# Ordering between TensorE and VectorE on the double-buffered window-sum PSUM banks in the scheduled GNN rounds

A Trainium2 kernel in raw Bass, reviewed for correctness before it was run.

## The reference

~~~python
import numpy as np
import jax
import jax.numpy as jnp
def _softmax(x, axis=-1):
    return jax.nn.softmax(x, axis=axis)
def _gelu(x):
    return jax.nn.gelu(x, approximate=True)
def _silu(x):
    return jax.nn.silu(x)
def _sigmoid(x):
    return jax.nn.sigmoid(x)
def _layernorm(x, axis=-1, eps=1e-05):
    m = jnp.mean(x, axis=axis, keepdims=True)
    v = jnp.var(x, axis=axis, keepdims=True)
    return (x - m) / jnp.sqrt(v + eps)
def _scatter_add(tgt, idx, src, axis=0):
    return tgt.at[idx].add(src)
def _segment_sum(src, seg, n):
    return jax.ops.segment_sum(src, seg, n)
kernel_name = 'mk_gnn_resnorm_d1_gnn_r8_328efe'
def setup_inputs(seed: int=0):
    np.random.seed(seed)
    _w = jnp.asarray
    def _rec_inputs():
        import jax
        import jax.numpy as jnp
        _gk = jax.random.key(seed)
        x = -0.000202 + 1 * jax.random.normal(jax.random.fold_in(_gk, 1), (12500, 128), jnp.float32)
        src = jax.random.randint(jax.random.fold_in(_gk, 2), (400000,), 0, 12500, jnp.int32)
        dst = jax.random.randint(jax.random.fold_in(_gk, 3), (400000,), 0, 12500, jnp.int32)
        _o = jnp.argsort(dst, stable=True)
        src = src[_o]
        dst = dst[_o]
        edge_attr_64 = 0.000189758 + 1.00013 * jax.random.normal(jax.random.fold_in(_gk, 11), (400000, 64), jnp.float32)
        return (x, src, dst, edge_attr_64)
    x, src, dst, edge_attr_64 = _rec_inputs()
    def _L0_gnn_setup():
        import jax, jax.numpy as jnp
        import numpy as np
        N_NODES = 6250
        N_EDGES = 100000
        NODE_DIM = 128
        EDGE_DIM = 64
        HID = 64
        LN_EPS = 1e-05
        def _mlp2(h, W1, b1, W2, b2):
            return jax.nn.silu(h @ W1 + b1) @ W2 + b2
        key = jax.random.key(seed)
        ks = jax.random.split(key, 24)
        s = 0.05
        def rn(k, shape):
            return jax.random.normal(k, shape, dtype=jnp.float32) * s
        inp = {'x': jax.random.normal(ks[0], (N_NODES, NODE_DIM), dtype=jnp.float32), 'edge_index': jax.random.randint(ks[1], (2, N_EDGES), 0, N_NODES, dtype=jnp.int32), 'edge_attr': jax.random.normal(ks[2], (N_EDGES, EDGE_DIM), dtype=jnp.float32), 'node_W1': rn(ks[3], (NODE_DIM, HID)), 'node_b1': jnp.zeros((HID,), jnp.float32), 'node_W2': rn(ks[4], (HID, HID)), 'node_b2': jnp.zeros((HID,), jnp.float32), 'edge_W1': rn(ks[5], (EDGE_DIM, HID)), 'edge_b1': jnp.zeros((HID,), jnp.float32), 'edge_W2': rn(ks[6], (HID, HID)), 'edge_b2': jnp.zeros((HID,), jnp.float32), 'msg_W1': rn(ks[7], (3 * HID, HID)), 'msg_b1': jnp.zeros((HID,), jnp.float32), 'msg_W2': rn(ks[8], (HID, HID)), 'msg_b2': jnp.zeros((HID,), jnp.float32), 'upd_W1': rn(ks[9], (NODE_DIM + HID, HID)), 'upd_b1': jnp.zeros((HID,), jnp.float32), 'upd_W2': rn(ks[10], (HID, NODE_DIM)), 'upd_b2': jnp.zeros((NODE_DIM,), jnp.float32), 'ln_g': jnp.ones((NODE_DIM,), jnp.float32), 'ln_b': jnp.zeros((NODE_DIM,), jnp.float32)}
        return inp
    _L0_gnn_all = _L0_gnn_setup()
    _L0_gnn_in = {k: v for k, v in _L0_gnn_all.items() if k in ('node_W1', 'node_b1', 'node_W2', 'node_b2', 'edge_W1', 'edge_b1', 'edge_W2', 'edge_b2', 'msg_W1', 'msg_b1', 'msg_W2', 'msg_b2', 'upd_W1', 'upd_b1', 'upd_W2', 'upd_b2', 'ln_g', 'ln_b')}
    del _L0_gnn_all
    return {'x': x, 'src': src, 'dst': dst, 'edge_attr_64': edge_attr_64, 'L0_gnn_node_W1': _L0_gnn_in['node_W1'], 'L0_gnn_node_b1': _L0_gnn_in['node_b1'], 'L0_gnn_node_W2': _L0_gnn_in['node_W2'], 'L0_gnn_node_b2': _L0_gnn_in['node_b2'], 'L0_gnn_edge_W1': _L0_gnn_in['edge_W1'], 'L0_gnn_edge_b1': _L0_gnn_in['edge_b1'], 'L0_gnn_edge_W2': _L0_gnn_in['edge_W2'], 'L0_gnn_edge_b2': _L0_gnn_in['edge_b2'], 'L0_gnn_msg_W1': _L0_gnn_in['msg_W1'], 'L0_gnn_msg_b1': _L0_gnn_in['msg_b1'], 'L0_gnn_msg_W2': _L0_gnn_in['msg_W2'], 'L0_gnn_msg_b2': _L0_gnn_in['msg_b2'], 'L0_gnn_upd_W1': _L0_gnn_in['upd_W1'], 'L0_gnn_upd_b1': _L0_gnn_in['upd_b1'], 'L0_gnn_upd_W2': _L0_gnn_in['upd_W2'], 'L0_gnn_upd_b2': _L0_gnn_in['upd_b2'], 'L0_gnn_ln_g': _L0_gnn_in['ln_g'], 'L0_gnn_ln_b': _L0_gnn_in['ln_b']}
def reference(x, src, dst, edge_attr_64, L0_gnn_node_W1, L0_gnn_node_b1, L0_gnn_node_W2, L0_gnn_node_b2, L0_gnn_edge_W1, L0_gnn_edge_b1, L0_gnn_edge_W2, L0_gnn_edge_b2, L0_gnn_msg_W1, L0_gnn_msg_b1, L0_gnn_msg_W2, L0_gnn_msg_b2, L0_gnn_upd_W1, L0_gnn_upd_b1, L0_gnn_upd_W2, L0_gnn_upd_b2, L0_gnn_ln_g, L0_gnn_ln_b):
    import jax
    import jax.numpy as jnp
    def _L0_gnn_ref(x, edge_index, edge_attr, node_W1, node_b1, node_W2, node_b2, edge_W1, edge_b1, edge_W2, edge_b2, msg_W1, msg_b1, msg_W2, msg_b2, upd_W1, upd_b1, upd_W2, upd_b2, ln_g, ln_b):
        import jax, jax.numpy as jnp
        import numpy as np
        N_NODES = 6250
        N_EDGES = 100000
        NODE_DIM = 128
        EDGE_DIM = 64
        HID = 64
        LN_EPS = 1e-05
        def _mlp2(h, W1, b1, W2, b2):
            return jax.nn.silu(h @ W1 + b1) @ W2 + b2
        num_nodes = x.shape[0]
        src = edge_index[0]
        dst = edge_index[1]
        h_nodes = _mlp2(x, node_W1, node_b1, node_W2, node_b2)
        h_edges = _mlp2(edge_attr, edge_W1, edge_b1, edge_W2, edge_b2)
        msg_in = jnp.concatenate([h_nodes[dst], h_nodes[src], h_edges], axis=-1)
        msgs = _mlp2(msg_in, msg_W1, msg_b1, msg_W2, msg_b2)
        agg_sum = jax.ops.segment_sum(msgs, dst, num_segments=num_nodes)
        counts = jax.ops.segment_sum(jnp.ones((msgs.shape[0],), msgs.dtype), dst, num_segments=num_nodes)
        agg = agg_sum / jnp.maximum(counts, 1.0)[:, None]
        upd = _mlp2(jnp.concatenate([x, agg], axis=-1), upd_W1, upd_b1, upd_W2, upd_b2)
        out = x + upd
        mu = jnp.mean(out, axis=-1, keepdims=True)
        var = jnp.mean(jnp.square(out - mu), axis=-1, keepdims=True)
        out = (out - mu) * jax.lax.rsqrt(var + LN_EPS) * ln_g + ln_b
        return out
    edge_index = jnp.stack([src, dst])
    x = _layernorm(x + _L0_gnn_ref(x, edge_index, edge_attr_64, L0_gnn_node_W1, L0_gnn_node_b1, L0_gnn_node_W2, L0_gnn_node_b2, L0_gnn_edge_W1, L0_gnn_edge_b1, L0_gnn_edge_W2, L0_gnn_edge_b2, L0_gnn_msg_W1, L0_gnn_msg_b1, L0_gnn_msg_W2, L0_gnn_msg_b2, L0_gnn_upd_W1, L0_gnn_upd_b1, L0_gnn_upd_W2, L0_gnn_upd_b2, L0_gnn_ln_g, L0_gnn_ln_b), axis=-1)
    return x
_drawn_inputs = setup_inputs
def setup_inputs(seed=0):
    import zlib
    import numpy as np
    out = dict(_drawn_inputs(seed))
    spreads = {'L0_gnn_node_b1': (0.0, 2.0),
     'L0_gnn_node_b2': (0.0, 2.0),
     'L0_gnn_edge_b1': (0.0, 2.0),
     'L0_gnn_edge_b2': (0.0, 2.0),
     'L0_gnn_msg_b1': (0.0, 2.0),
     'L0_gnn_msg_b2': (0.0, 2.0),
     'L0_gnn_upd_b1': (0.0, 2.0),
     'L0_gnn_upd_b2': (0.0, 2.0),
     'L0_gnn_ln_g': (1.0, 0.2),
     'L0_gnn_ln_b': (0.0, 0.1)}
    factors = {'edge_attr_64': 8.0,
     'L0_gnn_node_W1': 8.0,
     'L0_gnn_node_W2': 8.0,
     'L0_gnn_edge_W1': 8.0,
     'L0_gnn_edge_W2': 8.0,
     'L0_gnn_msg_W1': 8.0,
     'L0_gnn_msg_W2': 8.0}
    for name, (base, spread) in spreads.items():
        noise = np.random.default_rng([zlib.crc32(name.encode()), seed]).standard_normal(out[name].shape)
        drawn = base * np.exp(spread * noise) if base else spread * noise
        out[name] = jnp.asarray(drawn.astype(out[name].dtype))
    for name, factor in factors.items():
        out[name] = (out[name] * factor).astype(out[name].dtype)
    return out
~~~

## The kernel before

This version failed with a data race:

~~~text
PsumBankConflict: PSUM bank conflict (core 0): PE WRITE(p_sum) and the earlier DVE READ(p_sum) both use PSUM bank 4, partitions 0-31, and nothing orders them: the earlier instruction is DVE instruction #994 and engine PE is only synchronized with DVE instructions through #961. Two engines may not access one 2048-byte PSUM bank within the same 32-partition quadrant at the same time, reads included and whether or not their bytes overlap (here partitions 0-127 on DVE and 0-127 on PE): the bank is one single-ported RAM per partition and the hardware does not arbitrate. On trn2 the NEFF runs to completion and NRT reports TRAINIUM_NC_ERROR_TYPE_PSUM_COLLISION (NRT_EXEC_COMPLETED_WITH_ERR, code 1004), a colliding read can return corrupted data and a colliding Activation or DVE write is mostly dropped; measured for every pairing of a PE write, an Activation read or write and a DVE read or write in one block, clean across quadrants and across banks. Order the two with a semaphore wait, or put them on different banks. (neuron-cc's scheduler fences such pairs, in a pass concourse does not run; Tile serializes the accesses to each PSUM bank.)
Prior Instruction I-32572 : DVE TensorTensor out=[dt.float32@agg_set:R[DVE_tmp_32575][[12564, 128], [1, 64]]] in=[dt.float32@agg_set:R[DVE_tmp_32575][[12564, 128], [1, 64]], dt.float32@p_sum_set:[[1024, 128], [1, 64]]] op=AluOpType.add  update:S[sum_ok]++1
[cut]
~~~

Parts that the change does not touch are left out, as marked.

~~~python
import numpy as np
import concourse.bass as bass
import concourse.mybir as mybir
from contextlib import ExitStack
F32, I32 = mybir.dt.float32, mybir.dt.int32
ALU, ACT, AX = mybir.AluOpType, mybir.ActivationFunctionType, mybir.AxisListType
ds = bass.ds
P = 128
H = 64
D = 128
W = 64
TILES = 5
UE = TILES * P
HALF = UE // 2
ROUND = 25
CHUNKS = [5, 4, 4, 4, 4, 4]
SLOT_AT = [0, 5]
RING = 5
HOTS = 3
BRING = 9
BLAG = BRING - 1
LEAD = 5
GN = 500
GJ = 4
GP = GN // GJ
NB = 512
EPS = 1e-5
SPECIAL = [2, 4, 7, 9, 12, 14, 17, 19, 22, 24]
COLS = dict(vector=80, scalar=48)
COLBUF = 5
LEADIN = 3
HALF_AT = 13
LIST_AT = (21, 8)
LOAD = 32
AT = dict(load=0, mean=0, up=1, hidden=2, down=3, sum=4, norm1=5, affine=6, sum2=7, norm2=8,
          store=13, stored=15)
BANK = 512
# ... lines 38 to 40 left out
def program(nc, a, out, stack):
    def sb(name, shape, dt):
        return stack.enter_context(nc.sbuf_tensor(name, shape, dt))
    def ps(name, shape, dt=F32):
        return stack.enter_context(nc.psum_tensor(name, shape, dt))
    def sem(name):
        return stack.enter_context(nc.semaphore(name))
    N = a["x"].shape[0]
    E = a["edgeT"].shape[1]
    UNITS = E // UE
    GROUPS = N // GN
    ROUNDS = UNITS // ROUND
    WINDOWS = -(-N // W)
    NPAD = N + W
    assert UNITS * UE == E and ROUNDS * ROUND == UNITS and GROUPS * GN == N and ROUNDS == GROUPS
    assert sum(CHUNKS) == ROUND and LEAD + max(AT.values()) < ROUND
    PAIRS = -(-N // (2 * NB))
# ... lines 58 to 61 left out
    a_table = nc.dram_tensor("a_table", (NPAD, H), F32, kind="Internal").ap()
    b_table = nc.dram_tensor("b_table", (N, H), F32, kind="Internal").ap()
# ... lines 64 to 105 left out
    XR = 4
    SR = 3
# ... lines 108 to 149 left out
    CUT = BANK // 4
# ... lines 151 to 192 left out
    sum_mm = sem("sum_mm")
    sum_ok = sem("sum_ok")
    marks = {str(e.engine): sem(f"mark{n}") for n, e in enumerate((nc.sync, nc.gpsimd, nc.tensor, nc.scalar, nc.vector))}
    gen = {n: sem("gen_" + n) for n in ("in", "b", "hid_mm", "hid", "pre_mm", "pre", "msg", "hot", "sum", "done", "v")}
# ... lines 197 to 207 left out
    EARLY = BLAG
    FIRST = EARLY * TILES
# ... lines 210 to 233 left out
    def sync_nodes(eng):
        LAG = 3
# ... lines 236 to 353 left out
    STARTS_AT = 9
# ... lines 355 to 417 left out
            return step
        def both_ends():
            eng.wait_ge(s_ends, 2 * len(pieces))
            eng.tensor_reduce(spread[:, 0:1], ends[:, 0, :], AX.X, ALU.max).then_inc(s_v, 1)
            eng.tensor_reduce(spread[:, 1:2], ends[:, 1, :], AX.X, ALU.min).then_inc(s_v, 1)
        steps = [local_dst(n) for n in range(len(pieces))]
        steps += [piece_end(0, ALU.max, n) for n in range(len(pieces))]
        steps += [piece_end(1, ALU.min, n) for n in range(len(pieces))]
        beside = {5: [late_fold], STARTS_AT - 1: [window_starts], STARTS_AT: [window_spread], STARTS_AT + 1: steps[0:2]}
        for k in range(PAIRS):
            _, gs, n = pair_of[k]
            s = k % SR
            eng.wait_ge(s_ab, k + 1)
            if k == 0:
                eng.wait_ge(s_fcopy, 2)
            if k >= SR:
                eng.wait_ge(s_sta[s], 16 * stores(k, s))
                eng.wait_ge(s_stb[s], 16 * stores(k, s))
            rows, parts = n // GJ, gs * GJ
            eng.tensor_tensor(to_ab[0:rows, s, :, 0:parts, :].rearrange("p t q n -> p q t n"),
                              p_ab[k % 2][0:rows, 0:gs, :].rearrange("p g (j t n) -> p (g j) t n", j=GJ, t=2),
                              b_ab[0:rows, :, :].unsqueeze(1).to_broadcast([rows, parts, 2, H]), ALU.add).then_inc(s_abc, 1)
            for step in beside.get(k, []):
                step()
        for step in steps[2:] + [both_ends, schedule, marks_of_bad, constants]:
            step()
        eng.memset(u_hid[H:H + 1, :], 1.0)
        eng.wait_ge(s_bad, 1)
        eng.tensor_copy(flags[:, 0:1], p_flag)
        eng.tensor_tensor(flags[:, 1:2], p_flag, behind[:, 1:2], ALU.add).then_inc(s_flag, 1)
    def wait_alone(eng, s, value):
        eng.wait_ge(s, value)
        eng.sem_inc(marks[str(eng.engine)], 1)
    def chunk_of(i):
        c = next(c for c in range(len(CHUNKS)) if i < sum(CHUNKS[:c + 1]))
        return c, i - sum(CHUNKS[:c])
    def spot(i):
        c, at = chunk_of(i)
        return SLOT_AT[c % 2] + at
    def chunk_value(r, c, each):
        return each * ((len(CHUNKS) // 2) * r + c // 2 + 1)
    def b_slot(i):
        return i % BLAG if i < ROUND - 1 else BLAG
    def gathered(i):
        return [k for k in range(TILES) if not (i in SPECIAL and k == TILES - 1)]
    def b_value(r, i):
        each = [16 * len(gathered(j)) for j in range(ROUND) if b_slot(j) == b_slot(i)]
        so_far = [16 * len(gathered(j)) for j in range(i + 1) if b_slot(j) == b_slot(i)]
        return sum(each) * r + sum(so_far)
    def cols_value(who, r, i):
        k = SPECIAL.index(i)
        chunk = next(c for c in range(-1, i) if by(who, c + 1 + LEADIN) >= COLS[who] * (k + 1))
        return r * ROUND + chunk + 2
    def copied_columns(eng, who, copy, first, last):
        for q in range(first, last, LOAD):
            n = min(LOAD, last - q)
            _, nodes = nc.values_load_multi_w_load_instructions(
                lists[:, at_list[who] + q:at_list[who] + q + n], engines=[eng.engine], min_val=0, max_val=N - 1,
                skip_runtime_bounds_check_because="an edge's source is a node")
            of = [nT[:, ds(node, 1)] for node in nodes]
            for j in range(n):
                if j % 3 == 0:
                    for ap in of[j:j + 3]:
                        eng.lower_ap(ap)
                special, at = divmod(q + j, COLS[who])
                at += COLS["vector"] if who == "scalar" else 0
                end = copy(colbuf[:, special % COLBUF, at:at + 1], of[j])
        return end
    def list_part(who, half):
        cut = by(who, HALF_AT + LEADIN)
        return (first_cols[who], cut) if half == 0 else (cut, first_cols[who] + whole_round[who])
    def a_value(r, i):
        return 16 * ((ROUND // RING) * r + i // RING + 1)
    def choose(eng, first, body, general, steps):
        eng.wait_ge(s_flag, 1)
        outside = eng.value_load(flags[0:1, 0:1], min_val=0, max_val=2 * P)
        off_schedule = eng.value_load(flags[0:1, 1:2], min_val=0, max_val=2 * P + 1)
        with eng.If(off_schedule == 0):
            first(eng)
            body(eng, 0, None, {})
            with eng.Fori(0, GROUPS - 1) as g:
                body(eng, g + 1, g, {LEAD + at: step for at, step in steps.items()})
            for at in sorted(steps):
                steps[at](eng, GROUPS - 1, ROUNDS * ROUND + 1)
        with eng.Else():
            with eng.If(outside == 0):
                first(eng)
                with eng.Fori(0, ROUNDS) as r:
                    body(eng, r, None, {})
            with eng.Else():
                general(eng)
            with eng.Fori(0, GROUPS) as g:
                for at in sorted(steps):
                    steps[at](eng, g, None)
    def second_layer(eng, k, i):
        return eng.matmul(p_pre[:, i % 2, k * H:(k + 1) * H], comb[:, i % 2, k * P:(k + 1) * P],
                          wa_ring[:, i % RING, :], start=k == 0, stop=False)
    def source_term(eng, i, slot):
        n = len(gathered(i))
        last = eng.matmul(p_pre[:, i % 2, 0:n * H], ident[:, :],
                          b_ring[:, slot, 0:n, :].rearrange("p k n -> p (k n)"), start=False, stop=n == TILES)
        if i in SPECIAL:
            last = eng.matmul(p_pre[:, i % 2, n * H:(n + 1) * H], colbuf[:, SPECIAL.index(i) % COLBUF, :],
                              w_ab[0:H, H:2 * H], start=False, stop=True)
        return last
    def window_sums(eng, i):
        for k in range(TILES):
            last = eng.matmul(p_sum[:, i % 2, 0:W], msg[:, i % 2, k, :],
                              hot_ring[:, i % HOTS, k, :], start=k == 0, stop=k == TILES - 1)
        return last
    def scalar_message(eng, i, of):
        return eng.activation(msg[:, i % 2, :, 0:H], of, ACT.Silu)
    def scalar_hidden(eng, i, bank):
        for part in range(2):
            rows = slice(part * H, (part + 1) * H)
            last = eng.activation(comb[0:H, i % 2, part * HALF:(part + 1) * HALF], p_hid[rows, bank, 0:HALF],
                                  ACT.Silu, bias=b_e1[rows, :])
        return last
    def load_list(eng, r, half, done):
        for who in COLS:
            at, to = list_part(who, half)
            eng.dma_start(lists[:, at_list[who] + at:at_list[who] + to],
                          a["cols_" + who][ds(r * whole_round[who] + at, to - at)].unsqueeze(0)).then_inc(done, 16)
    def sync_first(eng):
        for who in COLS:
            n = first_cols[who]
            eng.dma_start(lists[:, at_list[who]:at_list[who] + n], a["cols_" + who][0:n].unsqueeze(0)).then_inc(lead_in, 16)
        load_list(eng, 0, 0, list_in[0])
        a_table_stored(eng)
    def vector_first(eng):
        eng.wait_ge(lead_in, 32)
        eng.wait_ge(s_nt, PAIRS)
        copied_columns(eng, "vector", eng.tensor_copy, 0, first_cols["vector"]).then_inc(col_ok["vector"], 1)
    def scalar_first(eng):
        eng.wait_ge(lead_in, 32)
        eng.wait_ge(s_nt, PAIRS)
        copied_columns(eng, "scalar", eng.copy, 0, first_cols["scalar"]).then_inc(col_ok["scalar"], 1)
    def sync_round(eng, r, g, steps):
        for i in range(ROUND):
            c, at = chunk_of(i)
            if at == 0:
                n = CHUNKS[c]
                first = r * (ROUND * UE) + i * UE
                here = slice(spot(i), spot(i) + n)
                wait_alone(eng, second_mm, r * ROUND + i + LEAD - CHUNKS[c - 1])
                cols = a["edgeT"][:, ds(first, n * UE)].rearrange("k (u c) -> k u c", c=UE)
                for part in range(2):
                    eng.dma_start(e_ring[part * H:(part + 1) * H, here, :], cols[:, :, part * HALF:(part + 1) * HALF])\
                       .then_inc(e_in[c % 2], 16)
                eng.dma_start(dst_ring[:, here, :].rearrange("p u c -> p (u c)"),
                              a["dst_row"][ds(first, n * UE)].partition_broadcast(H)).then_inc(d_in[c % 2], 16)
            start = eng.value_load(win_start[0:1, ds(r * ROUND + i, 1)], min_val=0, max_val=N - 1)
            wait_alone(eng, second_mm, r * ROUND + i + 1)
            eng.dma_start(wa_ring[H:P, i % RING, :], a_table[ds(start, W), :]).then_inc(a_in[i % RING], 16)
            if i in LIST_AT:
                half = LIST_AT.index(i)
                copied = r * ROUND + (HALF_AT + 1 if half == 0 else 1)
                wait_alone(eng, col_ok["vector"], copied)
                wait_alone(eng, col_ok["scalar"], copied)
                load_list(eng, r + 1 - half, half, list_in[half])
            if i in steps:
                steps[i](eng, g, None)
    def pool_gathers(eng, units):
        for u in units:
            r, i = divmod(u, ROUND)
            if u >= BLAG:
                wait_alone(eng, pre_mm, u - BLAG + 1)
            for k in gathered(i):
                eng.indirect_dma_start(b_ring[:, b_slot(i), k, :], None, b_table,
                                       bass.IndirectOffsetOnAxis(ap=src[:, u * TILES + k:u * TILES + k + 1], axis=0))\
                   .then_inc(b_in[b_slot(i)], 16)
    def hidden_mm(eng, r, i):
        c, at = chunk_of(i)
        if at == 0:
            wait_alone(eng, e_in[c % 2], chunk_value(r, c, 32))
        eng.matmul(p_hid[:, i % 2, 0:HALF], w_e1[:, :], e_ring[:, spot(i), :], start=True, stop=True)\
           .then_inc(hid_mm, 1)
    def tensor_round(eng, r, g, steps):
        hidden_mm(eng, r, 0)
        hidden_mm(eng, r, 1)
        for i in range(ROUND):
            done = r * ROUND + i + 1
            wait_alone(eng, a_in[i % RING], a_value(r, i))
            wait_alone(eng, hot_ok, done)
            eng.wait_ge(hid_ok, done)
            for k in range(TILES):
                last = second_layer(eng, k, i)
            last.then_inc(second_mm, 1)
            if i + 2 < ROUND:
                hidden_mm(eng, r, i + 2)
            if i >= 1:
                eng.wait_ge(msg_ok, done - 1)
                window_sums(eng, i - 1).then_inc(sum_mm, 1)
            wait_alone(eng, b_in[b_slot(i)], b_value(r, i))
            if i in SPECIAL:
                for who in COLS:
                    wait_alone(eng, col_ok[who], cols_value(who, r, i))
            source_term(eng, i, b_slot(i)).then_inc(pre_mm, 1)
            if i in steps:
                steps[i](eng, g, None)
        eng.wait_ge(msg_ok, r * ROUND + ROUND)
        window_sums(eng, ROUND - 1).then_inc(sum_mm, 1)
    def scalar_round(eng, r, g, steps):
        def front(i):
            eng.wait_ge(hid_mm, r * ROUND + i + 1)
            scalar_hidden(eng, i, i % 2).then_inc(hid_ok, 1)
        front(0)
        for i in range(ROUND):
            if i + 1 < ROUND:
                front(i + 1)
            if i in (0, HALF_AT):
                wait_alone(eng, list_in[i // HALF_AT], 32 * r + 32)
            copied_columns(eng, "scalar", eng.copy, by("scalar", i + LEADIN), by("scalar", i + LEADIN + 1))\
                .then_inc(col_ok["scalar"], 1)
            eng.wait_ge(pre_mm, r * ROUND + i + 1)
            scalar_message(eng, i, p_pre[:, i % 2, 0:TILES * H].rearrange("p (k n) -> p k n", n=H)).then_inc(msg_ok, 1)
            if i in steps:
                steps[i](eng, g, None)
    def vector_round(eng, r, g, steps):
        def front(i):
            c, at = chunk_of(i)
            u = r * ROUND + i
            eng.tensor_tensor(hot_ring[:, i % HOTS, :, :],
                              dst[:, ds(u * TILES, TILES)].bitcast(F32).unsqueeze(2).to_broadcast([P, TILES, W]),
                              p_iota.unsqueeze(1).to_broadcast([P, TILES, W]), ALU.is_equal)
            if at == 0:
                wait_alone(eng, d_in[c % 2], chunk_value(r, c, 16))
            eng.scalar_tensor_tensor(comb[H:P, i % 2, :], dst_ring[:, spot(i), :], win_from[:, ds(u, 1)],
                                     p_row.to_broadcast([H, UE]), ALU.subtract, ALU.is_equal).then_inc(hot_ok, 1)
        def add_sums(i):
            u = r * ROUND + i
            start = eng.value_load(win_start[0:1, ds(u, 1)], min_val=0, max_val=N - 1)
            eng.wait_ge(sum_mm, u + 1)
            window = agg[:, ds(start, W)]
            wait_alone(eng, sum_ok, u + 1)
            eng.tensor_tensor(window, window, p_sum[:, i % 2, 0:W], ALU.add).then_inc(sum_ok, 1)
        front(0)
        for i in range(ROUND):
            if i == 1:
                wait_alone(eng, second_mm, r * ROUND + 1 + LEAD)
            if i + 1 < ROUND:
                front(i + 1)
            if i in (0, HALF_AT):
                wait_alone(eng, list_in[i // HALF_AT], 32 * r + 32)
            copied_columns(eng, "vector", eng.tensor_copy, by("vector", i + LEADIN), by("vector", i + LEADIN + 1))\
                .then_inc(col_ok["vector"], 1)
            if i >= 1:
                add_sums(i - 1)
            if i in steps:
                steps[i](eng, g, r * ROUND + i + 1)
        add_sums(ROUND - 1)
    def nothing(eng):
        pass
    def up_load(eng, g, u):
        eng.dma_start(u_xT[:, :], a["xT"][:, ds(g * GN, GN)]).then_inc(s_ux, 16)
        eng.dma_start(u_x[:, :, :], a["x"][ds(g * GN, GN), :].rearrange("(p j) n -> p j n", j=GJ)).then_inc(s_ux, 16)
    def up_store(eng, g, u):
        wait_alone(eng, s_uo, g + 1)
        eng.dma_start(out[ds(g * GN, GN), :].rearrange("(p j) n -> p j n", j=GJ), o[:, :, :]).then_inc(s_out, 16)
    def up_stored(eng, g, u):
        wait_alone(eng, s_out, g * 16 + 16)
    def up_layer1(eng, g, u):
        wait_alone(eng, s_ux, g * 32 + 32)
        wait_alone(eng, s_um, g + 1)
        eng.matmul(p_up, w_ux[:, :], u_xT[:, :], start=True, stop=False)
        eng.matmul(p_up, w_ug[:, :], mean[:, :], start=False, stop=True).then_inc(s_uu, 1)
    def up_layer2(eng, g, u):
        wait_alone(eng, s_uh, g + 1)
        for j in range(GJ):
            last = eng.matmul(p_down[:, j * D:(j + 1) * D], u_hid[:, j:GN:GJ], w_u2[:, :], start=True, stop=True)
        last.then_inc(s_ud, 1)
    def up_hidden(eng, g, u):
        wait_alone(eng, s_uu, g + 1)
        eng.activation(u_hid[0:H, :], p_up, ACT.Silu, bias=b_u1[:, :]).then_inc(s_uh, 1)
    NEWTON = 3
    ROOT_GUESS = 0x5F3759DF
    MOMENTS = 5 + 3 * NEWTON
    LINKS = 7 + 2 * MOMENTS
    def link(eng, g, k, ins):
        ins.then_inc(s_uv, 1)
        wait_alone(eng, s_uv, g * LINKS + k)
    def up_mean(eng, g, u):
        cols = ds(g * GN, GN)
        if u is not None:
            wait_alone(eng, sum_ok, u)
        link(eng, g, 1, eng.tensor_scalar(p_inv, agg[H:2 * H, cols], 1.0, None, ALU.max))
        link(eng, g, 2, eng.reciprocal(p_inv, p_inv))
        eng.tensor_scalar(mean[H:H + 1, :], agg[H:H + 1, cols], 1.0, None, ALU.min)
        eng.tensor_tensor(mean[0:H, :], agg[0:H, cols], p_inv, ALU.mult).then_inc(s_um, 1)
    def moments(eng, g, k):
        for j in range(GJ):
            last = eng.bn_stats(stats[:, j, :], y[:, j, :])
        link(eng, g, k, last)
        for j in range(GJ):
            last = eng.bn_aggr(mv[:, j, :], stats[:, j, :])
        link(eng, g, k + 1, last)
        link(eng, g, k + 2, eng.tensor_scalar(var[:, :], mv[:, :, 1], EPS, None, ALU.add))
        link(eng, g, k + 3, eng.tensor_scalar(bits[:, :], var[:, :].bitcast(I32), 1, None, ALU.logical_shift_right))
        link(eng, g, k + 4, eng.tensor_scalar(rstd[:, :].bitcast(I32), bits[:, :], -1, ROOT_GUESS, ALU.mult, ALU.add))
        for n in range(NEWTON):
            m = k + 5 + 3 * n
            link(eng, g, m, eng.tensor_tensor(half[:, :], rstd[:, :], rstd[:, :], ALU.mult))
            link(eng, g, m + 1, eng.scalar_tensor_tensor(half[:, :], half[:, :], -0.5, var[:, :], ALU.mult, ALU.mult))
            link(eng, g, m + 2, eng.scalar_tensor_tensor(rstd[:, :], half[:, :], 1.5, rstd[:, :], ALU.add, ALU.mult))
    def normed(eng, to):
        for j in range(GJ):
            last = eng.tensor_scalar(to[:, j, :], y[:, j, :], mv[:, j, 0:1], rstd[:, j:j + 1], ALU.subtract, ALU.mult)
        return last
    def wide(t):
        return t[0:GP, :].unsqueeze(1).to_broadcast([GP, GJ, D])
    def up_sum(eng, g, u):
        wait_alone(eng, s_ud, g + 1)
        link(eng, g, 3, eng.tensor_tensor(y[:, :, :], p_down.rearrange("p (j n) -> p j n", n=D), u_x[:, :, :], ALU.add))
        moments(eng, g, 4)
    def up_norm1(eng, g, u):
        link(eng, g, 4 + MOMENTS, normed(eng, z))
    def up_affine(eng, g, u):
        link(eng, g, 5 + MOMENTS, eng.tensor_tensor(z[:, :, :], z[:, :, :], wide(ln_g), ALU.mult))
        link(eng, g, 6 + MOMENTS, eng.tensor_tensor(z[:, :, :], z[:, :, :], wide(ln_b), ALU.add))
    def up_sum2(eng, g, u):
        link(eng, g, 7 + MOMENTS, eng.tensor_tensor(y[:, :, :], z[:, :, :], u_x[:, :, :], ALU.add))
        moments(eng, g, 8 + MOMENTS)
    def up_norm2(eng, g, u):
        normed(eng, o).then_inc(s_uo, 1)
    sync_updates = {AT["load"]: up_load, AT["store"]: up_store, AT["stored"]: up_stored}
    tensor_updates = {AT["up"]: up_layer1, AT["down"]: up_layer2}
    scalar_updates = {AT["hidden"]: up_hidden}
    vector_updates = {AT["mean"]: up_mean, AT["sum"]: up_sum, AT["norm1"]: up_norm1, AT["affine"]: up_affine,
                      AT["sum2"]: up_sum2, AT["norm2"]: up_norm2}
    def sync_general(eng):
        with eng.Fori(0, UNITS) as u:
            wait_alone(eng, gen["done"], u + 1)
            for part in range(2):
                eng.dma_start(e_ring[part * H:(part + 1) * H, 0, :], a["edgeT"][:, ds(u * UE + part * HALF, HALF)])\
                   .then_inc(gen["in"], 16)
            eng.dma_start(src_raw[:, :], a["src"][:, ds(u * TILES, TILES)]).then_inc(gen["in"], 16)
            eng.dma_start(dst_raw[:, :], a["dst"][:, ds(u * TILES, TILES)]).then_inc(gen["in"], 16)
    def pool_general(eng):
        a_table_stored(eng)
        for u in range(EARLY):
            eng.wait_ge(b_in[b_slot(u)], 16 * len(gathered(u)))
        with eng.Fori(0, UNITS) as u:
            wait_alone(eng, gen["in"], 64 * u + 64)
            for k in range(TILES):
                eng.indirect_dma_start(b_ring[:, 0, k, :], None, b_table,
                                       bass.IndirectOffsetOnAxis(ap=src_raw[:, k:k + 1], axis=0))\
                   .then_inc(gen["b"], 16)
                eng.indirect_dma_start(a_rows[:, k, :], None, a_table,
                                       bass.IndirectOffsetOnAxis(ap=dst_raw[:, k:k + 1], axis=0))\
                   .then_inc(gen["b"], 16)
    def tensor_general(eng):
        with eng.Fori(0, UNITS) as u:
            wait_alone(eng, gen["in"], 64 * u + 64)
            eng.matmul(p_hid[:, 0, 0:HALF], w_e1[:, :], e_ring[:, 0, :], start=True, stop=True).then_inc(gen["hid_mm"], 1)
            wait_alone(eng, gen["hid"], u + 1)
            for k in range(TILES):
                last = eng.matmul(p_pre[:, 0, k * H:(k + 1) * H], comb[0:H, 0, k * P:(k + 1) * P], wa_ring[0:H, 0, :],
                                  start=True, stop=True)
            last.then_inc(gen["pre_mm"], 1)
            wait_alone(eng, gen["msg"], u + 1)
            with eng.Fori(0, WINDOWS) as k:
                wait_alone(eng, gen["hot"], u * WINDOWS + k + 1)
                window_sums(eng, 0).then_inc(gen["sum"], 1)
    def scalar_general(eng):
        with eng.Fori(0, UNITS) as u:
            wait_alone(eng, gen["hid_mm"], u + 1)
            scalar_hidden(eng, 0, 0).then_inc(gen["hid"], 1)
            wait_alone(eng, gen["pre"], u + 1)
            scalar_message(eng, 0, b_ring[:, 0, :, :]).then_inc(gen["msg"], 1)
    def vector_general(eng):
        with eng.Fori(0, UNITS) as u:
            links = u * (3 + 2 * WINDOWS)
            wait_alone(eng, gen["b"], 32 * TILES * u + 32 * TILES)
            wait_alone(eng, gen["pre_mm"], u + 1)
            rows = b_ring[:, 0, :, :]
            eng.tensor_tensor(rows, p_pre[:, 0, 0:TILES * H].rearrange("p (k n) -> p k n", n=H), rows, ALU.add)\
               .then_inc(gen["v"], 1)
            wait_alone(eng, gen["v"], links + 1)
            eng.tensor_tensor(rows, rows, a_rows[:, :, :], ALU.add).then_inc(gen["pre"], 1)
            eng.tensor_copy(dst_f[:, :], dst_raw[:, :]).then_inc(gen["v"], 1)
            eng.tensor_scalar(iota_k[:, :], iota[:, :], float(-W), None, ALU.add).then_inc(gen["v"], 1)
            wait_alone(eng, gen["v"], links + 3)
            with eng.Fori(0, WINDOWS) as k:
                here = links + 3 + 2 * k
                eng.tensor_scalar(iota_k[:, :], iota_k[:, :], float(W), None, ALU.add).then_inc(gen["v"], 1)
                wait_alone(eng, gen["v"], here + 1)
                eng.tensor_tensor(hot_ring[:, 0, :, :], dst_f[:, :].unsqueeze(2).to_broadcast([P, TILES, W]),
                                  iota_k[:, :].unsqueeze(1).to_broadcast([P, TILES, W]), ALU.is_equal)\
                   .then_inc(gen["hot"], 1)
                wait_alone(eng, gen["sum"], u * WINDOWS + k + 1)
                window = agg[:, ds(k * W, W)]
                eng.tensor_tensor(window, window, p_sum[:, 0, 0:W], ALU.add).then_inc(gen["v"], 1)
                wait_alone(eng, gen["v"], here + 2)
            eng.sem_inc(gen["done"], 1)
    with nc.Block() as block:
        @block.sync
        def _(eng):
            sync_nodes(eng)
            choose(eng, sync_first, sync_round, sync_general, sync_updates)
            eng.wait_ge(s_out, 16 * GROUPS)
        @block.gpsimd
# ... lines 819 to 843 left out
        def _(eng):
            vector_nodes(eng)
            eng.sem_inc(sum_ok, 1)
            eng.sem_inc(gen["done"], 1)
            eng.wait_ge(s_pool, 5)
# ... lines 849 to 866 left out
def kernel(**inputs):
# ... lines 868 to 871 left out
    aps = {k[3:]: nc.dram_tensor(k, t.shape, mybir.dt.from_np(t.dtype), kind="ExternalInput").ap()
           for k, t in arrays.items()}
    out = nc.dram_tensor("out", inputs["x"].shape, F32, kind="ExternalOutput").ap()
# ... lines 875 to 878 left out
~~~

## The change

Each round handles 25 units of edges. TensorE sums a unit's messages into one of two `p_sum` banks, and VectorE adds that bank into a sliding window of `agg`. Inside the loop, the wait on `hot_ok` already places a bank's next write after VectorE's earlier read of it. The last unit is summed after the loop, so the change makes TensorE wait there on `sum_ok` until the bank's previous sums have been added.

~~~diff
--- before.py
+++ after.py
@@ -614,8 +614,9 @@
                     wait_alone(eng, col_ok[who], cols_value(who, r, i))
             source_term(eng, i, b_slot(i)).then_inc(pre_mm, 1)
             if i in steps:
                 steps[i](eng, g, None)
+        wait_alone(eng, sum_ok, r * ROUND + ROUND - 1)
         eng.wait_ge(msg_ok, r * ROUND + ROUND)
         window_sums(eng, ROUND - 1).then_inc(sum_mm, 1)
     def scalar_round(eng, r, g, steps):
         def front(i):
~~~

## The check

The check is the build for the chip, then a run in the instruction-level simulator with its race detector on. The run must end, and the outputs must be finite and agree with the reference within bounds. The ways it can end:

A. it passes
B. a data race: two accesses to the same memory (SBUF, PSUM or DRAM) that nothing orders, a PSUM bank conflict among them
C. a semaphore race: a wait that different increments can meet, or an increment or clear that is not ordered with a wait and can change what the wait sees
D. deadlock or hang: instructions wait on each other for ever, whether the build finds the cycle, the simulator stops, or the run times out
E. NaN or inf turns up in an output or on the way
F. wrong values: finite, but they differ from the reference by more than the check allows
G. a read of memory that was never written or still holds another tile's data, or an access out of bounds
H. the build refuses the kernel: no space, an operand or instruction that the hardware rules do not allow, or a check of the builder such as low-precision accumulation
I. the chip stops the program with an error

## The review, before the run

**The reported conflict.** Per round, PE writes `p_sum[:, i % 2, 0:W]` and DVE reads it in `add_sums(i)`. In iteration i DVE runs `front(i+1)`, then the column copies, then `add_sums(i-1)`.

Inside the loop PE waits for `hot_ok >= r*25+i+1`, which is `front(i)`. DVE issues that in iteration i-1, after `add_sums(i-3)`. PE then writes `window_sums(i-1)`, and `add_sums(i-3)` was the last reader of that bank. This is covered.

The tail `window_sums(24)` has no later `hot_ok` wait. Its bank was last read by `add_sums(22)`, which follows `front(24)` and about 32 copies. That matches #961 against #994 in the report. The PSUM page of the Trainium skill counts a read against a write in one bank and quadrant as a collision, so an ordering is required.

**The new wait's value.** `sum_ok` starts at 1 through `eng.sem_inc(sum_ok, 1)`. `add_sums(u)` waits for u+1 and raises it to u+2. For u = 25r+22 the result is 25r+24, exactly `r * ROUND + ROUND - 1`. One less would still race.

Waiting for 25r+26 would hang, because `add_sums(24)` needs the very sums PE is about to write.

**Deadlock.** `add_sums(22)` needs `sum_mm >= 25r+23`, which comes from `window_sums(22)`, issued at PE iteration 23. DVE's work before it needs nothing PE issues after the new wait. No cycle.

**Semaphore order.** Every `sum_ok` increment is made by DVE, and each is chained by `wait_alone(eng, sum_ok, u + 1)`. The count is monotone and never cleared. `sum_ok` may already be 25r+25 when PE waits, which is harmless under >=.

**Round boundary with odd ROUND.** Units 24 and 0 share bank 0.
- `window_sums(0)` of the next round follows `hot_ok` of `front(1)`, which follows `add_sums(24)`: safe.
- `window_sums(1)` follows `add_sums(23)`; `window_sums(2)` follows `front(3)`, hence `add_sums(0)`: safe.
- `hot_ring` slot 0 holds units 24 and 0. `front(0)` comes after `add_sums(24)`, which waited for `sum_mm`: safe.
- `comb`: `front(2)` is held by `second_mm >= 25r+6`, and the others by the preceding `add_sums`: safe.

**Other PSUM banks.**
- `p_hid`: `hidden_mm(i+2)` follows the wait on `hid_ok` for unit i: safe.
- `p_pre`: `hid_ok(i)` comes after `scalar_message(i-2)` on ACT: safe.
- `msg`: `pre_mm(i)` comes after `window_sums(i-1)`: safe.

**Rings.**
- `b_ring`: reuse is at least 8 units apart, with `pre_mm >= u-7`: safe.
- `colbuf`: a slot is rewritten about 7 units after its read, and DVE then knows `source_term(i-2)` is done: safe.
- `lists`: halves are reloaded only after `col_ok` reaches 25r+14 or 25r+1, which matches the copies: safe.

**Update steps, first run in round 1.** The failing version stopped in round 0, so these were not reached there.
- `s_uv`: 2 + 1 + 14 + 1 + 2 + 1 + 14 = 35 = `LINKS`.
- The chain `s_um`, `s_uu`, `s_uh`, `s_ud`, `s_uo`, `s_out` orders `p_inv`, `p_up`, `p_down`, `u_x`, `mean` and `o` across groups.
- `up_mean` waits for 25r+6, which is `add_sums` of the unit just finished; the final group uses 626: right.
- The steps follow one another over iterations 5 to 20, with no engine waiting on a later step.

**Numerics.** Arithmetic is unchanged. The integer root guess rounds in fp32, but three Newton steps absorb that.

**Least trusted place.** The parts left out: the bank layout of `p_up`, `p_inv` and `p_iota`, the padding rows of `a_table` up to `NPAD`, and the column lists read for round 25. These matter only after round 0. `p_iota` (128 × 64) does not fit disjointly beside a 500-column `p_up` or a full `p_down`. Sharing a bank with `p_hid`, `p_pre` or `p_sum` should already have shown up in round 0.

A 82, B 7, C 2, D 2, E 1, F 3, G 2, H 1, I 0.

Forecast: A.

## The result

The version failed with a semaphore race.

~~~text
SemaphoreRace: The program ends on core 0 but no engine of the core is ordered after these semaphore increments. Wait for each on core 0 before the program ends (a plain Pool drain also waits for Pool's own DMAs):
  semaphore $151 column_list_in0: SP (I-1199) (incremented it to 816), SP (I-1206) (incremented it to 832)
~~~

## The repair

A later version passed the same check. Against the failing version:

~~~diff
--- before.py
+++ after.py
@@ -482,34 +482,38 @@
                 special, at = divmod(q + j, COLS[who])
                 at += COLS["vector"] if who == "scalar" else 0
                 end = copy(colbuf[:, special % COLBUF, at:at + 1], of[j])
         return end
     def list_part(who, half):
         cut = by(who, HALF_AT + LEADIN)
         return (first_cols[who], cut) if half == 0 else (cut, first_cols[who] + whole_round[who])
     def a_value(r, i):
         return 16 * ((ROUND // RING) * r + i // RING + 1)
-    def choose(eng, first, body, general, steps):
+    def choose(eng, first, body, general, steps, last=None):
         eng.wait_ge(s_flag, 1)
         outside = eng.value_load(flags[0:1, 0:1], min_val=0, max_val=2 * P)
         off_schedule = eng.value_load(flags[0:1, 1:2], min_val=0, max_val=2 * P + 1)
         with eng.If(off_schedule == 0):
             first(eng)
             body(eng, 0, None, {})
             with eng.Fori(0, GROUPS - 1) as g:
                 body(eng, g + 1, g, {LEAD + at: step for at, step in steps.items()})
+            if last:
+                last(eng)
             for at in sorted(steps):
                 steps[at](eng, GROUPS - 1, ROUNDS * ROUND + 1)
         with eng.Else():
             with eng.If(outside == 0):
                 first(eng)
                 with eng.Fori(0, ROUNDS) as r:
                     body(eng, r, None, {})
+                if last:
+                    last(eng)
             with eng.Else():
                 general(eng)
             with eng.Fori(0, GROUPS) as g:
                 for at in sorted(steps):
                     steps[at](eng, g, None)
     def second_layer(eng, k, i):
         return eng.matmul(p_pre[:, i % 2, k * H:(k + 1) * H], comb[:, i % 2, k * P:(k + 1) * P],
                           wa_ring[:, i % RING, :], start=k == 0, stop=False)
     def source_term(eng, i, slot):
@@ -538,18 +542,20 @@
             at, to = list_part(who, half)
             eng.dma_start(lists[:, at_list[who] + at:at_list[who] + to],
                           a["cols_" + who][ds(r * whole_round[who] + at, to - at)].unsqueeze(0)).then_inc(done, 16)
     def sync_first(eng):
         for who in COLS:
             n = first_cols[who]
             eng.dma_start(lists[:, at_list[who]:at_list[who] + n], a["cols_" + who][0:n].unsqueeze(0)).then_inc(lead_in, 16)
         load_list(eng, 0, 0, list_in[0])
         a_table_stored(eng)
+    def sync_last(eng):
+        eng.wait_ge(list_in[0], 32 * ROUNDS + 32)
     def vector_first(eng):
         eng.wait_ge(lead_in, 32)
         eng.wait_ge(s_nt, PAIRS)
         copied_columns(eng, "vector", eng.tensor_copy, 0, first_cols["vector"]).then_inc(col_ok["vector"], 1)
     def scalar_first(eng):
         eng.wait_ge(lead_in, 32)
         eng.wait_ge(s_nt, PAIRS)
         copied_columns(eng, "scalar", eng.copy, 0, first_cols["scalar"]).then_inc(col_ok["scalar"], 1)
     def sync_round(eng, r, g, steps):
@@ -808,19 +814,19 @@
                 wait_alone(eng, gen["sum"], u * WINDOWS + k + 1)
                 window = agg[:, ds(k * W, W)]
                 eng.tensor_tensor(window, window, p_sum[:, 0, 0:W], ALU.add).then_inc(gen["v"], 1)
                 wait_alone(eng, gen["v"], here + 2)
             eng.sem_inc(gen["done"], 1)
     with nc.Block() as block:
         @block.sync
         def _(eng):
             sync_nodes(eng)
-            choose(eng, sync_first, sync_round, sync_general, sync_updates)
+            choose(eng, sync_first, sync_round, sync_general, sync_updates, sync_last)
             eng.wait_ge(s_out, 16 * GROUPS)
         @block.gpsimd
         def _(eng):
             pool_nodes(eng)
             eng.wait_ge(s_src, 16)
             pool_gathers(eng, range(EARLY))
             eng.wait_ge(s_src, 32)
             eng.wait_ge(s_flag, 1)
             outside = eng.value_load(flags[0:1, 0:1], min_val=0, max_val=2 * P)
~~~

## Which parts matter

Each of these was run through the same check:

- only the part of the repair at lines 491 to 491 (from `def choose(eng, first, body, general, steps):`) of the failing version: failed with a semaphore race, as before
- only the part of the repair at lines 547 to 547 (from `def vector_first(eng):`) of the failing version: failed with a semaphore race, as before
- the repair without its part at lines 500 to 500 (from `for at in sorted(steps):`) of the failing version: failed with a semaphore race, as before
- the repair without its part at lines 507 to 507 (from `with eng.Else():`) of the failing version: passed the check
- the repair without its part at lines 817 to 817 (from `choose(eng, sync_first, sync_round, sync_general, sync_updates)`) of the failing version: failed with a semaphore race, as before

## Why

**The fault.** SP fetches the first half of each round's column lists one round ahead, and the last such fetch belongs to a round that does not exist. Nothing ever waits for it.

In `sync_round`, `LIST_AT = (21, 8)`, so at unit 21 `half` is 0. SP then runs `load_list(eng, r + 1 - half, half, list_in[half])`, which loads the first half of round r + 1 on `list_in[0]`. The line has no condition on r.

**The sizes.** N is 12500 and `GN` is 500, so `GROUPS` is 25. The assertion `ROUNDS == GROUPS` makes `ROUNDS` 25 as well, so r runs from 0 to 24.

**Increments of `list_in[0]`.** Each `load_list` starts two DMAs, one per entry of `COLS`, with `.then_inc(done, 16)` on each.
- `sync_first` calls `load_list(eng, 0, 0, list_in[0])`: 32.
- Rounds 0 to 23 add 32 each: 32 + 24 × 32 = 800.
- Round 24 adds the pair for round 25, taking the count to 816 and then 832.

**Waits.** VectorE and ScalarE wait at unit 0 with `wait_alone(eng, list_in[i // HALF_AT], 32 * r + 32)`. The largest value is 32 × 24 + 32 = 800. After the rounds, the printed code on SP waits only on the update semaphores, and last on `eng.wait_ge(s_out, 16 * GROUPS)`.

So the increments to 816 and 832 are the two that no engine is ordered after. They are exactly the two in the message. The other half balances: `list_in[1]` receives 25 × 32 = 800, and its last wait is for 800.

**The change under review.** The new `sum_ok` wait did not cause this. The prefetch and its waits are untouched by the diff, so the version before had the same imbalance and stopped earlier on the bank conflict. The failing run reached the end of the program without that conflict, and the passing version keeps the wait.

**The repair.** `sync_last` waits with `eng.wait_ge(list_in[0], 32 * ROUNDS + 32)`, which is 832. `choose` calls it after the last round, and the `sync` block passes it in. SP is then ordered after both DMAs before the program ends.

The runs of parts agree:
- The new signature of `choose` alone, or the definition of `sync_last` alone, failed as before: nothing calls the wait.
- Without the argument at line 817, `last` stays `None`, and it failed as before.
- Without the call at line 500, it failed as before. That call sits under `off_schedule == 0`, so the checked inputs take this branch.
- Without the call at line 507, it passed. That call serves the branch `outside == 0` under `Else`, which runs the same `sync_first` and 25 rounds. By the same count it would leave 816 and 832 unawaited there too, so the call is needed for other inputs. No run shown exercises it.

**Cure or silence.** The repair is a real ordering: the DMAs have finished when SP ends. It keeps the useless load of round 25. Leaving that load out would also remove the imbalance (not run).

**Not settled.** The contents of the column arrays beyond round 24 are in left-out lines. The runs only show that reading them raised no error on these inputs.

## On a chip

Harm to this kernel's output is unlikely, since no printed code reads the bytes of the last pair of loads; this rests on the code. The DMA page of the Trainium skill says that completion is not FIFO per issuing engine, so the final `s_out` wait is no general proof that these loads have finished. What a chip does with a DMA that outlives the program is not shown.

## The review in hindsight

The forecast was A, with 2 for the right letter. The step that fell short is "`lists`: halves are reloaded only after `col_ok` reaches 25r+14 or 25r+1, which matches the copies: safe." What it says is right, but it closes only one direction, that a half is not overwritten before it is copied. The review never counted `list_in[0]` itself, and so did not ask whether every load is waited for.

The review even saw the extra load: it names "the column lists read for round 25" as a place of little trust. It treated that only as a question about left-out code. The printed lines were enough: `load_list(eng, r + 1 - half, half, list_in[half])` with half 0 in 25 rounds plus one call in `sync_first` gives 832, while `32 * r + 32` ends at 800.

The work on the change was right. The value 25r+24 for `sum_ok` held, and the run got past the bank conflict to the program's end. The review did look past round 0 once the reported conflict was closed, but it did not compare final counts with final waits.

## What to carry to other kernels

In a loop that prefetches one trip ahead, compare each DMA semaphore's final count with the largest value any engine waits for. A prologue load plus one load per trip gives one more than consumers that take one per trip, and this checker rejects a program that ends with no engine of the core ordered after such an increment (a plain Pool drain also waits for Pool's own DMAs). When a version stopped early on one fault, do these end-of-program counts for the untouched code too, because removing the first fault lets the run reach them. Where a program has several branches, put the closing wait on each branch that issues those loads, since a run exercises only the branch its inputs choose; on a branch that does not issue them, such as `general` here, the same wait would never be met.
